# Splitting the first token tile's attention on ScalarE and GpSimd during the last step, with reordered loads, stacking and final sum

A Trainium2 kernel in raw Bass, reviewed for correctness before it was run.

## The reference

~~~python
import numpy as np
import jax
import jax.numpy as jnp
def _softmax(x, axis=-1):
    return jax.nn.softmax(x, axis=axis)
def _gelu(x):
    return jax.nn.gelu(x, approximate=True)
def _silu(x):
    return jax.nn.silu(x)
def _sigmoid(x):
    return jax.nn.sigmoid(x)
def _layernorm(x, axis=-1, eps=1e-05):
    m = jnp.mean(x, axis=axis, keepdims=True)
    v = jnp.var(x, axis=axis, keepdims=True)
    return (x - m) / jnp.sqrt(v + eps)
def _scatter_add(tgt, idx, src, axis=0):
    return tgt.at[idx].add(src)
def _segment_sum(src, seg, n):
    return jax.ops.segment_sum(src, seg, n)
kernel_name = 'mk_xattn_seq_d1_seqx_r4_1aaac0'
def setup_inputs(seed: int=0):
    np.random.seed(seed)
    _w = jnp.asarray
    def _rec_inputs():
        import jax
        import jax.numpy as jnp
        _rk = jax.random.key(seed)
        x = -0.000125 + 0.9999 * jax.random.normal(jax.random.fold_in(_rk, 1), (2, 512, 1024), jnp.float32)
        _lenS = 512 - jax.random.randint(jax.random.fold_in(_rk, 7), (2,), 0, max(1, 512 // 4) + 1, jnp.int32)
        _lenS2 = 1024 - jax.random.randint(jax.random.fold_in(_rk, 8), (2,), 0, max(1, 1024 // 4) + 1, jnp.int32)
        _ctx_4096P = jax.random.normal(jax.random.fold_in(_rk, 11), (2, 16, 1024), jnp.float32)
        _ctx_4096c = jax.random.dirichlet(jax.random.fold_in(_rk, 511), 0.3 * jnp.ones((16,), jnp.float32), (2, 1024))
        _ctx_4096t = jnp.einsum('bsk,bkd->bsd', _ctx_4096c, _ctx_4096P)
        _ctx_4096t = _ctx_4096t * jax.lax.rsqrt(jnp.mean(jnp.square(_ctx_4096t)) + 1e-12) * 0.953939
        ctx_4096 = 0.000227908 + 0.99994 * (_ctx_4096t + 0.3 * jax.random.normal(jax.random.fold_in(_rk, 611), (2, 1024, 1024), jnp.float32))
        _validS = jnp.arange(512)[None, :] < _lenS[:, None]
        _validS2 = jnp.arange(1024)[None, :] < _lenS2[:, None]
        _causal = jnp.tril(jnp.ones((512, 512), dtype=bool))
        mask_BxS2_bf1 = jnp.ones((2, 1024), dtype=bool)
        return (x, ctx_4096, mask_BxS2_bf1)
    x, ctx_4096, mask_BxS2_bf1 = _rec_inputs()
    def _L0_xattn_setup():
        import jax, jax.numpy as jnp
        import numpy as np
        HIDDEN = 1024
        HEADS = 32
        HEAD_DIM = HIDDEN // HEADS
        LN_EPS = 1e-05
        def _split_heads(x):
            B, S, _ = x.shape
            return x.reshape(B, S, HEADS, HEAD_DIM).transpose(0, 2, 1, 3)
        key = jax.random.key(seed)
        ks = jax.random.split(key, 7)
        B, S, SLOTS = (2, 1024, 128)
        hidden_states = jax.random.normal(ks[0], (B, S, HIDDEN), dtype=jnp.float32)
        memory_keys = jax.random.normal(ks[1], (B, SLOTS, HIDDEN), dtype=jnp.float32)
        memory_values = jax.random.normal(ks[2], (B, SLOTS, HIDDEN), dtype=jnp.float32)
        attention_mask = jnp.ones((B, SLOTS), dtype=jnp.bool_)
        Wq = jax.random.normal(ks[3], (HIDDEN, HIDDEN), dtype=jnp.float32) / np.sqrt(HIDDEN)
        Wout = jax.random.normal(ks[4], (HIDDEN, HIDDEN), dtype=jnp.float32) / np.sqrt(HIDDEN)
        ln_gamma = jnp.ones((HIDDEN,), dtype=jnp.float32)
        ln_beta = jnp.zeros((HIDDEN,), dtype=jnp.float32)
        return dict(hidden_states=hidden_states, memory_keys=memory_keys, memory_values=memory_values, attention_mask=attention_mask, Wq=Wq, Wout=Wout, ln_gamma=ln_gamma, ln_beta=ln_beta)
    _L0_xattn_all = _L0_xattn_setup()
    _L0_xattn_in = {k: v for k, v in _L0_xattn_all.items() if k in ('Wq', 'Wout', 'ln_gamma', 'ln_beta')}
    del _L0_xattn_all
    return {'x': x, 'ctx_4096': ctx_4096, 'mask_BxS2_bf1': mask_BxS2_bf1, 'L0_xattn_Wq': _L0_xattn_in['Wq'], 'L0_xattn_Wout': _L0_xattn_in['Wout'], 'L0_xattn_ln_gamma': _L0_xattn_in['ln_gamma'], 'L0_xattn_ln_beta': _L0_xattn_in['ln_beta']}
def reference(x, ctx_4096, mask_BxS2_bf1, L0_xattn_Wq, L0_xattn_Wout, L0_xattn_ln_gamma, L0_xattn_ln_beta):
    import jax
    import jax.numpy as jnp
    def _L0_xattn_ref(hidden_states, memory_keys, memory_values, attention_mask, Wq, Wout, ln_gamma, ln_beta):
        import jax, jax.numpy as jnp
        import numpy as np
        HIDDEN = 1024
        HEADS = 32
        HEAD_DIM = HIDDEN // HEADS
        LN_EPS = 1e-05
        def _split_heads(x):
            B, S, _ = x.shape
            return x.reshape(B, S, HEADS, HEAD_DIM).transpose(0, 2, 1, 3)
        residual = hidden_states
        mu = jnp.mean(hidden_states, axis=-1, keepdims=True)
        var = jnp.var(hidden_states, axis=-1, keepdims=True)
        x = (hidden_states - mu) * jax.lax.rsqrt(var + LN_EPS) * ln_gamma + ln_beta
        Q = _split_heads(x @ Wq.T)
        K = _split_heads(memory_keys)
        V = _split_heads(memory_values)
        scale = HEAD_DIM ** (-0.5)
        scores = jnp.einsum('bhsd,bhtd->bhst', Q, K) * scale
        mask = attention_mask[:, None, None, :]
        scores = jnp.where(mask, scores, -jnp.inf)
        probs = jax.nn.softmax(scores, axis=-1)
        attn = jnp.einsum('bhst,bhtd->bhsd', probs, V)
        B, _, S, _ = attn.shape
        attn = attn.transpose(0, 2, 1, 3).reshape(B, S, HIDDEN)
        out = attn @ Wout.T
        return residual + out
    x = _L0_xattn_ref(x, ctx_4096, ctx_4096, mask_BxS2_bf1, L0_xattn_Wq, L0_xattn_Wout, L0_xattn_ln_gamma, L0_xattn_ln_beta)
    return x
_drawn_inputs = setup_inputs
def setup_inputs(seed=0):
    import zlib
    import numpy as np
    out = dict(_drawn_inputs(seed))
    spreads = {'L0_xattn_ln_gamma': (1.0, 0.2), 'L0_xattn_ln_beta': (0.0, 0.364)}
    factors = {}
    for name, (base, spread) in spreads.items():
        noise = np.random.default_rng([zlib.crc32(name.encode()), seed]).standard_normal(out[name].shape)
        drawn = base * np.exp(spread * noise) if base else spread * noise
        out[name] = jnp.asarray(drawn.astype(out[name].dtype))
    for name, factor in factors.items():
        out[name] = (out[name] * factor).astype(out[name].dtype)
    return out
~~~

## The kernel before

This version passed the check below.

Parts that the change does not touch are left out, as marked.

~~~python
import numpy as np
import concourse.bass as bass
from concourse import mybir
F32 = mybir.dt.float32
F32R = mybir.dt.float32r
BF16 = mybir.dt.bfloat16
U8 = mybir.dt.uint8
ALU = mybir.AluOpType
ACT = mybir.ActivationFunctionType
BATCH, S, HID = 2, 512, 1024
T = 1024
HD = 32
P = 128
HPG = P // HD
GROUPS = HID // P
STEPS = GROUPS * BATCH
TOK = BATCH * S
TOK_TILES = TOK // P
KCH = HID // P
TT = T // P
ST = S // P
RING = 4
MASK = 3 * HD
BIAS = MASK + 1
ROWS = BIAS + 2
SCALE = float(HD) ** -0.5
W_IN = [1, 0] + [g % 2 for g in range(2, GROUPS)]
EPS = 1e-5
BIG = 1.75 * 2.0 ** 127
POOL_TILES = (0, 1, 2, 4, 5, 6)
ADDS = len(POOL_TILES) - 1
SUM_SLOT = 1
FIRST_DIRECT = min(set(range(TT)) - set(POOL_TILES))
DVE_T = 32
STACKED = 2 * HPG * 16
M_ITEMS = HPG * ST
WOUT_BLOCKS = HID // P
SUMS_AT = (2, 5, 7)
LAST_SUMS_AT = (2, 3, 4)
PROJECTED = [0, 2, 3, 1] + list(range(4, STEPS))
# ... lines 41 to 48 left out
FIRST_STEP = [
# ... lines 50 to 58 left out
STEP = [
# ... lines 60 to 68 left out
def is_first(n):
    return isinstance(n, int) and n == 0
def items_of(n):
    items = [([i for i in with_01 if n + i[1] < STEPS], [i for i in with_23 if n + i[1] < STEPS])
             for with_01, with_23 in (FIRST_STEP if n == 0 else STEP)]
    if n == STEPS - 2:
        items[TT - 1] = (wout(0), wout(1))
    if n == STEPS - 1:
        items = [([], []) for _ in range(TT)]
        for o, tt in zip(range(2, WOUT_BLOCKS), (1, 2, 3, 5, 6, 7)):
            items[tt] = ([], wout(o))
# ... lines 80 to 86 left out
WITH_GROUP = [with_group(0, 0, 0), with_group(1, 0, 2), with_group(2, 2, 4), with_group(3, 6, 3), with_group(4, 9, 3),
              with_group(5, 12, 3), with_group(6, 15, 1), [("bias", 0), ("keys", 1)]]
ORDER = [("wq", 0), ("keys", 0)] + [i for items in WITH_GROUP for i in items]
BUFFER = {item: at % 2 for at, item in enumerate(ORDER)}
FIRST_PARITY = len(ORDER) % 2
BEFORE = 3 + M_ITEMS
BEFORE_1 = BEFORE + vector_items(FIRST_STEP)
PER_STEP = vector_items(STEP)
STEP_PARITY = (FIRST_PARITY + len(flat(FIRST_STEP))) % 2
def vector_freed(n):
    return BEFORE_1 + PER_STEP * (n - 1)
VECTOR_FREED_LAST = vector_freed(STEPS - 2) + vector_items(items_of(STEPS - 2))
VECTOR_FREED_ALL = VECTOR_FREED_LAST + vector_items(items_of(STEPS - 1))
LAST_PARITY = (STEP_PARITY + len(flat(items_of(STEPS - 2)))) % 2
def build(nc, x, ctx, mask, wq, wout, gamma, beta, out):
    def sb(name, shape, dt):
        return nc.alloc_sbuf_tensor(name, shape, dt)
    ident = sb("ident", [P, P], F32)
    ones = sb("ones", [P, HD], F32)
    QA = sb("QA", [P, STEPS, S], F32)
    R = sb("R", [P, RING * HPG * (T + S)], F32R)
    KSZ, QSZ = HPG * T, HPG * S
    q_at = {2: RING * KSZ, 3: RING * KSZ + QSZ, 1: RING * KSZ + 2 * QSZ, 0: RING * KSZ + 3 * QSZ}
    KS = [R[:, r * KSZ:(r + 1) * KSZ].rearrange("p (h t) -> p h t", h=HPG) for r in range(RING)]
    QS = [R[:, q_at[r]:q_at[r] + QSZ].rearrange("p (h s) -> p h s", h=HPG) for r in range(RING)]
# ... lines 112 to 119 left out
    AH = [at.rearrange("p (g n) -> p g n", g=GROUPS) for at in (R[:, q_at[2]:q_at[2] + HID], KTh[:, :])]
    AL = [at.rearrange("p (g n) -> p g n", g=GROUPS) for at in (R[:, q_at[2] + HID:q_at[2] + 2 * HID], KTl[:, :])]
    C = [sb(f"C{r}", [P, TT, P], F32) for r in range(RING)]
    WR = [C[i][:, :, :].rearrange("p a c -> p (a c)") for i in range(2)]
    YT = [C[3][:, 4 * i:4 * i + 4, :].rearrange("p a c -> p (a c)") for i in range(2)]
    PR = sb("PR", [P, RING, HPG, S], F32)
    XS = PR[:, :, :, :].rearrange("p a b c -> p (a b c)").rearrange("p (t c) -> p t c", t=TOK_TILES)
    acc = sb("acc", [P, HPG, S], F32)
    WS = [acc[:, 2 * g:2 * g + 2, :].rearrange("p a b -> p (a b)") for g in range(2)]
    QT = sb("QT", [P, 2, S], F32R)
# ... lines 130 to 135 left out
    mx = sb("mx", [P, 2, (ST - 1) * HPG + P], F32)
    onesrow = QA[0:2, STEPS - 8:STEPS - 4, :]
    maskadd = QA[0:BATCH, STEPS - 4:STEPS - 2, :].rearrange("p n s -> p (n s)")
    maskrow = rsum[0:BATCH, 0:T // 4].bitcast(U8)
    SPARE = 100
# ... lines 141 to 149 left out
    GAM, BET = 0, 32
    MX = [nc.alloc_psum_tensor(f"MX{i}", [P, T], F32) for i in range(2)]
    SX = [nc.alloc_psum_tensor(f"SX{i}", [P, S], F32) for i in range(2)]
    PV = nc.alloc_psum_tensor("PV", [P, S], F32)
    SM = nc.alloc_psum_tensor("SM", [P, S], F32)
    QP = [PV, SM]
# ... lines 156 to 174 left out
    gate = sem("gate")
    pv_done, pv_copied, sums_done, rsum_done, attn_done = (
        sem("pv_done"), sem("pv_copied"), sem("sums_done"), sem("rsum_done"), sem("attn_done"))
    wo_in = [sem(f"wo_in{g}") for g in range(2)]
    wo_ready, wo_hi = sem("wo_ready"), sem("wo_hi")
    xr_in = [sem(f"xr_in{q}") for q in range(2)]
    ah_done, al_done, o_ready, o_added = sem("ah_done"), sem("al_done"), sem("o_ready"), sem("o_added")
    out_in = [sem(f"out_in{q}") for q in range(2)]
    ctx_v = ctx.rearrange("b (t p) (g c) -> p b t g c", p=P, c=P)
# ... lines 184 to 186 left out
    wo_v = wout.rearrange("(g p) c -> p g c", p=P)
    QAt = QA[:, :, :].rearrange("p (g b) s -> p g (b s)", b=BATCH)
    FIRST_ROWS, LATER_ROWS = 16 * 5, 16 * 3
    LOOPS = STEPS // RING - 1
    APART = range(LOOPS * RING + 1, STEPS)
    with nc.Block() as block:
        @block.sync
        def _(sp):
            def load_values(r, b, g):
                sp.dma_start(C[r][:, :, :], ctx_v[:, b, :, bass.ds(g, 1), :].rearrange("p t a c -> p t (a c)")).then_inc(c_in[r], 16)
            def load_wq(par, g):
                sp.dma_start(WS[par], wq_v[:, bass.ds(g, 1), :].rearrange("p a c -> p (a c)")).then_inc(w_in[par], 16)
            for t in range(ST):
                sp.dma_start(XS[:, t, :], xt_v[:, t, :]).then_inc(x_in[t], 16)
            load_values(0, 0, 0)
            load_wq(0, 0)
            for t in range(ST, TOK_TILES):
                sp.dma_start(XS[:, t, :], xt_v[:, t, :]).then_inc(x_in[t], 16)
            load_wq(1, 1)
            load_values(1, 1, 0)
            load_values(2, 0, 1)
            def key_rows(r):
                for h in range(HPG):
                    own = slice(h * HD, (h + 1) * HD)
                    sp.dma_start(KS[r][0:2 * HD, h, :].bitcast(F32),
                                 KTh[own, :].bitcast(F32).unsqueeze(1).to_broadcast([HD, 2, T])).then_inc(keys_in, 16)
                    sp.dma_start(KS[r][2 * HD:3 * HD, h, :].bitcast(F32), KTl[own, :].bitcast(F32)).then_inc(keys_in, 16)
            def query_rows(r):
                for h in range(HPG):
                    own = slice(h * HD, (h + 1) * HD)
                    sp.dma_start(QS[r][0:2 * HD, h, :].bitcast(F32), QT[own, :, :].bitcast(F32)).then_inc(queries_in, 16)
                    sp.dma_start(QS[r][2 * HD:3 * HD, h, :].bitcast(F32), QTh[own, :].bitcast(F32)).then_inc(queries_in, 16)
            def keys_split(n):
                sp.wait_ge(kt_hi, n + 1)
                sp.wait_ge(kt_lo, n + 1)
            def queries_split(n):
                sp.wait_ge(qt_hi, n + 1)
                sp.wait_ge(qt_lo, n + 1)
            def stack(n, u):
                keys_split(n)
                key_rows(u % RING)
                queries_split(n)
                query_rows(u % RING)
            def bias_rows(n, u):
                r = u % RING
                sp.wait_ge(bt_lo, n + 1)
                sp.dma_start(QS[r][BIAS:BIAS + 1, :, :].bitcast(F32), BTh[:, :].bitcast(F32)).then_inc(bias_in, 16)
                sp.dma_start(QS[r][BIAS + 1:ROWS, :, :].bitcast(F32), BTl[:, :].bitcast(F32)).then_inc(bias_in, 16)
            def fixed_rows():
                sp.wait_ge(onesrow_ready, 1)
                sp.wait_ge(mask_ready, 1)
                for b, row in enumerate((MASK, SPARE)):
                    sp.dma_start(KS[0][row:row + 1, :, :].bitcast(F32),
                                 maskadd[b:b + 1, :].unsqueeze(1).to_broadcast([1, HPG, T])).then_inc(rows_in[0], 16)
                sp.dma_start(QS[0][MASK:BIAS, :, :].bitcast(F32), onesrow[0:1, :, :]).then_inc(rows_in[0], 16)
                for half in range(2):
                    hs = slice(2 * half, 2 * half + 2)
                    sp.dma_start(KS[0][BIAS:ROWS, hs, :].rearrange("p h t -> p (h t)").bitcast(F32),
                                 onesrow.rearrange("p n s -> p (n s)")).then_inc(rows_in[0], 16)
            def later_rows(r):
                row = (MASK, SPARE)[r % BATCH]
                sp.dma_start(KS[r][MASK:BIAS, :, :].bitcast(F32), KS[0][row:row + 1, :, :].bitcast(F32)).then_inc(rows_in[r], 16)
                sp.dma_start(KS[r][BIAS:ROWS, :, :].bitcast(F32), KS[0][BIAS:ROWS, :, :].bitcast(F32)).then_inc(rows_in[r], 16)
                sp.dma_start(QS[r][MASK:BIAS, :, :].bitcast(F32), QS[0][MASK:BIAS, :, :].bitcast(F32)).then_inc(rows_in[r], 16)
            def next_wq(par, g):
                sp.wait_ge(wt_ready, g + 1)
                load_wq(par, g + 2)
            keys_split(0)
            key_rows(0)
            fixed_rows()
            next_wq(0, 0)
            next_wq(1, 1)
            queries_split(0)
            query_rows(0)
            with sp.Fori(1, GROUPS // 2 - 1) as i:
                for g in range(2):
                    next_wq(g, 2 * i + g)
            bias_rows(0, 0)
            sp.wait_ge(q_done, BATCH * GROUPS - 1)
            keys_split(1)
            key_rows(1)
            queries_split(1)
            sp.wait_ge(q_done, BATCH * GROUPS)
            query_rows(1)
            sp.wait_ge(rows_in[0], FIRST_ROWS)
            for r in range(1, RING):
                later_rows(r)
            load_values(3, 1, 1)
            stack(2, 2)
            bias_rows(1, 1)
            def step(n, u, g, values, stacks, bias):
                if stacks:
                    stack(n + 2, u + 2)
                if values:
                    sp.wait_ge(pv_done, n)
                    load_values((u + 3) % RING, (u + 3) % BATCH, g)
                if bias:
                    bias_rows(n + 1, u + 1)
            with sp.Fori(0, LOOPS) as j:
                for u in range(1, RING + 1):
                    step(RING * j + u, u, 2 * j + (u + 3) // BATCH, True, True, True)
            for n in APART:
                if n == STEPS - 2:
                    for g in range(2):
                        sp.wait_ge(pv_done, n - 1 + g)
                        sp.dma_start(WR[g], wo_v[:, g, :]).then_inc(wo_in[g], 16)
                step(n, n % RING, (n + 3) // BATCH, n + 3 < STEPS, n + 2 < STEPS, n + 1 < STEPS)
            with sp.Fori(0, WOUT_BLOCKS // 2 - 1) as i:
                for g in range(2):
                    sp.wait_ge(wo_ready, 2 * i + g + 1)
                    sp.dma_start(WR[g], wo_v[:, bass.ds(2 * i + g + 2, 1), :].rearrange("p a c -> p (a c)")).then_inc(wo_in[g], 16)
            sp.wait_ge(sums_done, STEPS)
            for q in range(2):
                sp.dma_start(XS[:, q, :], xt_v[:, q, :]).then_inc(xr_in[q], 16)
            def store(t, q):
                sp.wait_ge(o_added, 2 * t + 2)
                sp.dma_start(out_v[:, bass.ds(t, 1), :].rearrange("p a c -> p (a c)"), XS[:, 2 + q, :]).then_inc(out_in[q], 16)
            with sp.Fori(0, TOK_TILES // 2 - 1) as i:
                for q in range(2):
                    t = 2 * i + q
                    store(t, q)
                    sp.dma_start(XS[:, q, :], xt_v[:, bass.ds(t + 2, 1), :].rearrange("p a c -> p (a c)")).then_inc(xr_in[q], 16)
            store(TOK_TILES - 2, 0)
            for half in range(2):
                cs = slice(half * S, (half + 1) * S)
                sp.wait_ge(o_added, 2 * TOK_TILES - 1 + half)
                sp.dma_start(out_v[:, TOK_TILES - 1, cs], XS[:, 3, cs]).then_inc(out_in[1], 16)
            sp.wait_ge(out_in[0], 16 * TOK_TILES // 2)
            sp.wait_ge(out_in[1], 16 * (TOK_TILES // 2 + 1))
        @block.gpsimd
        def _(pool):
            pool.sem_inc(attn_done, 1)
            nc.gpsimd.memset(aux[:, :], 0.0).then_inc(const_done, 1)
            nc.gpsimd.memset(ident[:, :], 0.0).then_inc(const_done, 1)
            nc.gpsimd.memset(ones[:, :], 1.0).then_inc(const_done, 1)
            pool.wait_ge(const_done, 3)
            nc.gpsimd.affine_select(out=ident[:, :], in_=ident[:, :], compare_op=ALU.not_equal, fill=1.0,
                                    base=0, pattern=[[-1, P]], channel_multiplier=1).then_inc(const_done, 1)
            nc.gpsimd.memset(mx[:, :, :], 0.0).then_inc(const_done, 1)
            nc.gpsimd.memset(onesrow, 1.0).then_inc(onesrow_ready, 1)
            pool.sem_inc(pool_used, ADDS)
            def normalise(n):
                pool.wait_ge(pv_copied, n + 1)
                pool.wait_ge(rsum_done, n + 1)
                pool.sem_inc(gate, 1)
                at = QA[:, bass.ds(n, 1), :].rearrange("p a s -> p (a s)")
                nc.gpsimd.tensor_tensor(at, at, rsum[:, :], ALU.mult).then_inc(attn_done, 1)
            def add_probs(n, k):
                first, tt = POOL_TILES[0], POOL_TILES[k + 1]
                if k == 0:
                    if not is_first(n):
                        pool.wait_ge(sums_done, n)
                else:
                    pool.wait_ge(pool_used, ADDS * n + ADDS + k)
                pool.wait_ge(exp_done, 2 + TT * HPG * n + HPG * (tt + 1))
                a = PR[:, first % RING, :, :] if k == 0 else acc[:, :, :]
                nc.gpsimd.tensor_tensor(acc[:, :, :], a, PR[:, tt % RING, :, :], ALU.add).then_inc(pool_used, 1)
            def step(n, last=False):
                for k in range(ADDS):
                    add_probs(n, k)
                    if last and k == ADDS - 2:
                        normalise(n - 1)
                if not is_first(n) and not last:
                    normalise(n - 1)
            step(0)
            with pool.Fori(0, LOOPS) as j:
                for u in range(1, RING + 1):
                    step(RING * j + u)
            for n in APART:
                step(n, n == STEPS - 1)
            normalise(STEPS - 1)
        @block.scalar
        def _(act):
            act.wait_ge(const_done, 1)
            act.dma_start(aux[GAM:GAM + KCH, :], gamma.rearrange("(k p) -> k p", p=P)).then_inc(aux_in, 16)
            act.dma_start(aux[BET:BET + KCH, :], beta.rearrange("(k p) -> k p", p=P)).then_inc(aux_in, 16)
            act.dma_start(maskrow, mask).then_inc(mask_in, 16)
            def deviations(b):
                act.wait_ge(var_ready, b + 1)
                ts = slice(b * ST, (b + 1) * ST)
                nc.scalar.activation(sd[:, ts], veps[:, ts], ACT.Sqrt).then_inc(sd_ready, 1)
            def normalised(t):
                act.wait_ge(norm_ready, t // ST + 1)
                nc.scalar.activation(XS[:, t, :], XS[:, t, :], ACT.Identity, scale=rstd[:, t:t + 1],
                                     bias=nmr[:, t:t + 1]).then_inc(xn_ready, 1)
            def scaled(i):
                k = i % KCH
                act.wait_ge(xt_ready, i + 1)
                if i >= 2:
                    act.wait_ge(xt_split, i - 1)
                nc.scalar.activation(YT[i % 2], SX[i % 2][:, :], ACT.Identity, scale=cols[:, GAM + k:GAM + k + 1],
                                     bias=cols[:, BET + k:BET + k + 1]).then_inc(y_ready, 1)
            def key_high(n, par):
                act.wait_ge(kt_ready, n + 1)
                if not is_first(n):
                    act.wait_ge(keys_in, STACKED * n)
                nc.scalar.activation(KTh[:, :], MX[par][:, :], ACT.Copy).then_inc(kt_hi, 1)
            deviations(0)
            for t in range(ST):
                normalised(t)
            def wt_high(g):
                act.wait_ge(wt_ready, g + 1)
                nc.scalar.activation(WTh[W_IN[g]], MX[BUFFER["wq", g]][:, :], ACT.Copy).then_inc(wt_hi, 1)
            key_high(0, BUFFER["keys", 0])
            act.wait_ge(cols_ready, 1)
            scaled(0)
            wt_high(0)
# ... lines 394 to 398 left out
            def q_copy(n, step_of):
                act.wait_ge(q_done, n + 1)
                nc.scalar.activation(QA[:, step_of, :], QP[step_of % BATCH][:, :], ACT.Copy).then_inc(q_copied, 1)
            def bias_high(n, par):
                act.wait_ge(bt_ready, n + 1)
                if not is_first(n):
                    act.wait_ge(bias_in, 32 * n)
                nc.scalar.activation(BTh[:, :], MX[par][0:HPG, 0:S], ACT.Copy).then_inc(bt_hi, 1)
            act.sem_inc(q_copied, 2)
            act.wait_ge(keys_in, STACKED)
            wt_high(1)
            scaled(KCH)
# ... lines 411 to 414 left out
            for n in range(1, 2 * BATCH):
                if n == 2 * BATCH - 1:
                    act.wait_ge(q_done, 2 * BATCH - 1)
                    wt_high(2)
                q_copy(n, PROJECTED[n])
            act.wait_ge(rows_in[0], FIRST_ROWS)
            for g in range(2, GROUPS):
                if g + 1 < GROUPS:
                    act.wait_ge(q_done, BATCH * g)
                    wt_high(g + 1)
                else:
                    bias_high(0, BUFFER["bias", 0])
                    act.wait_ge(q_done, BATCH * g)
                    nc.scalar.activation(warm[:, :], cols[:, 0:1], ACT.Exp)
                    key_high(1, BUFFER["keys", 1])
                for b in range(BATCH):
                    q_copy(BATCH * g + b, BATCH * g + b)
            def exps(n, u, tt, pair):
                for h in (2 * pair, 2 * pair + 1):
                    q = TT * HPG * n + HPG * tt + h
                    if h == 0:
                        act.wait_ge(tile_used, TT * n + tt + 1)
                        old, m = (tt - RING, n) if tt >= RING else (tt + RING, n - 1)
                        if old in POOL_TILES:
                            act.wait_ge(pool_used, ADDS * m + ADDS + max(POOL_TILES.index(old), 1))
                    act.wait_ge(scores_ready, q + 1)
                    nc.scalar.activation(PR[:, tt % RING, h, :], SX[h % 2][:, :], ACT.Exp, scale=SCALE).then_inc(exp_done, 1)
            act.sem_inc(exp_done, 2)
            def pv_copy(n):
                act.wait_ge(pv_done, n + 1)
                nc.scalar.activation(QA[:, bass.ds(n, 1), :].rearrange("p a s -> p (a s)"), PV[:, :], ACT.Copy).then_inc(pv_copied, 1)
            def high_and_bias(n, items, at):
                for kind, a, i in items:
                    if kind == "keys":
                        key_high(n + a, at % 2)
                    if kind == "bias":
                        bias_high(n + a, at % 2)
                    at += 1
                return at
            def step(n, u, items, at, first=False):
                for tt in range(TT):
                    exps(n, u, tt, 0)
                    if tt == 0 and not first:
                        pv_copy(n - 1)
                    at = high_and_bias(n, items[tt][0], at)
                    exps(n, u, tt, 1)
                    at = high_and_bias(n, items[tt][1], at)
            step(0, 0, FIRST_STEP, FIRST_PARITY, first=True)
            with act.Fori(0, LOOPS) as j:
                for u in range(1, RING + 1):
                    step(RING * j + u, u, STEP, STEP_PARITY)
            for n in APART:
                step(n, n % RING, items_of(n), STEP_PARITY)
            pv_copy(STEPS - 1)
        @block.vector
        def _(dve):
            links = [0]
            def link(ins):
                links[0] += 1
                ins.then_inc(chain, 1)
                dve.wait_ge(chain, links[0])
            def statistics(b):
                ts = slice(b * ST, (b + 1) * ST)
                for t in range(b * ST, (b + 1) * ST):
                    dve.wait_ge(x_in[t], 16)
                    for half in range(2):
                        ins = nc.vector.bn_stats(stats[:, t, half, :], XS[:, t, half * S:(half + 1) * S])
                link(ins)
                for t in range(b * ST, (b + 1) * ST):
                    ins = nc.vector.bn_aggr(mv[:, t, :], stats[:, t, :, :].rearrange("p a b -> p (a b)"))
                link(ins)
                nc.vector.tensor_scalar(veps[:, ts], mv[:, ts, 1], EPS, None, ALU.add).then_inc(var_ready, 1)
            def norm_factors(b):
                ts = slice(b * ST, (b + 1) * ST)
                dve.wait_ge(sd_ready, b + 1)
                link(nc.vector.reciprocal(rstd[:, ts], sd[:, ts]))
                link(nc.vector.tensor_tensor(newt[:, ts], rstd[:, ts], rstd[:, ts], ALU.mult))
                link(nc.vector.tensor_tensor(newt[:, ts], newt[:, ts], veps[:, ts], ALU.mult))
                link(nc.vector.tensor_scalar(newt[:, ts], newt[:, ts], -0.5, 1.5, ALU.mult, ALU.add))
                link(nc.vector.tensor_tensor(rstd[:, ts], rstd[:, ts], newt[:, ts], ALU.mult))
                nc.vector.scalar_tensor_tensor(nmr[:, ts], mv[:, ts, 0], -1.0, rstd[:, ts], ALU.mult, ALU.mult).then_inc(norm_ready, 1)
            def split_x(i):
                b, k = divmod(i, KCH)
                dve.wait_ge(y_ready, i + 1)
                link(nc.vector.tensor_copy(XTh[b][:, k, :], YT[i % 2]))
                nc.vector.tensor_tensor(XTl[b][:, k, :], YT[i % 2], XTh[b][:, k, :].bitcast(F32), ALU.subtract).then_inc(xt_split, 1)
            def key_low(n, par):
                dve.wait_ge(kt_hi, n + 1)
                nc.vector.tensor_tensor(KTl[:, :], MX[par][:, :], KTh[:, :].bitcast(F32), ALU.subtract).then_inc(kt_lo, 1)
                dve.wait_ge(kt_lo, n + 1)
                dve.sem_inc(mx_freed, 1)
            def w_low(g):
                dve.wait_ge(wt_hi, g + 1)
                nc.vector.tensor_tensor(WTl[W_IN[g]], MX[BUFFER["wq", g]][:, :], WTh[W_IN[g]].bitcast(F32), ALU.subtract).then_inc(wt_lo, 1)
            statistics(0)
            norm_factors(0)
# ... lines 511 to 524 left out
            def split_queries(n):
# ... lines 526 to 529 left out
                dve.wait_ge(qt_hi, n + 1)
                nc.vector.tensor_tensor(QTl, q, QTh.bitcast(F32), ALU.subtract).then_inc(qt_lo, 1)
            def maximum(n, u, i, par):
                h, st = divmod(i, ST)
# ... lines 534 to 537 left out
            def bias_low(n, par):
                dve.wait_ge(bt_hi, n + 1)
                nc.vector.tensor_tensor(BTl[:, :], MX[par][0:HPG, 0:S], BTh[:, :].bitcast(F32), ALU.subtract).then_inc(bt_lo, 1)
                dve.wait_ge(bt_lo, n + 1)
                dve.sem_inc(mx_freed, 1)
            def invert_sums(n, part):
                if part == 0:
                    dve.wait_ge(sums_done, n + 1)
                    dve.wait_ge(attn_done, 1 + n)
                    nc.vector.transpose(rsum[:, :], SM[:, :]).then_inc(sums_turned, 1)
                if part == 1:
# ... lines 549 to 566 left out
            def wout_parts(o, par):
# ... lines 568 to 572 left out
                nc.vector.tensor_tensor(WOl[half][:, :, n:n + P], src, WOh[half][:, :, n:n + P].bitcast(F32),
                                        ALU.subtract).then_inc(mx_freed, 1)
            def step(n, u, items, at, sums_at=SUMS_AT, first=False):
                for tt in range(TT):
                    if tt in sums_at and not first:
                        invert_sums(n - 1, sums_at.index(tt))
                    for kind, a, i in items[tt][0] + items[tt][1]:
                        if kind == "keys":
                            if a == 2:
                                split_queries(n + a)
                            key_low(n + a, at % 2)
                        if kind == "bias":
                            bias_low(n + a, at % 2)
                        if kind == "wout":
                            wout_parts(i, at % 2)
                        if kind == "max":
                            maximum(n + a, u + a, i, at % 2)
                        at += 1
            step(0, 0, FIRST_STEP, FIRST_PARITY, first=True)
            with dve.Fori(0, LOOPS) as j:
                for u in range(1, RING + 1):
                    n = RING * j + u
                    step(n, u, STEP, STEP_PARITY)
            for n in APART[:-1]:
                step(n, n % RING, items_of(n), STEP_PARITY)
            n = STEPS - 1
            step(n, n % RING, items_of(n), LAST_PARITY, LAST_SUMS_AT)
            def split_attn(t, q):
                src = QAt[:, :, bass.ds(t * P, P)]
                nc.vector.tensor_copy(AH[q][:, :, :], src).then_inc(ah_done, 1)
                dve.wait_ge(ah_done, t + 1)
                nc.vector.tensor_tensor(AL[q][:, :, :], src, AH[q][:, :, :].bitcast(F32), ALU.subtract).then_inc(al_done, 1)
            def add_residual(t, i, q, stored=True):
                dve.wait_ge(xr_in[q], 16 * (i + 1))
                if stored:
                    dve.wait_ge(out_in[q], 16 * i)
                for half in range(2):
                    dve.wait_ge(o_ready, 2 * t + half + 1)
                    cs = slice(half * S, (half + 1) * S)
                    nc.vector.tensor_tensor(XS[:, 2 + q, cs], XS[:, q, cs], MX[q][:, cs], ALU.add).then_inc(o_added, 1)
            dve.wait_ge(attn_done, STEPS)
            split_attn(0, 0)
            split_attn(1, 1)
            for part in range(3):
                invert_sums(STEPS - 1, part)
            for q in range(2):
                add_residual(q, 0, q, stored=False)
                split_attn(q + 2, q)
            dve.wait_ge(attn_done, 1 + STEPS)
            with dve.Fori(1, TOK_TILES // 2 - 1) as i:
                for q in range(2):
                    add_residual(2 * i + q, i, q)
                    split_attn(2 * i + q + 2, q)
            for q in range(2):
                add_residual(TOK_TILES - 2 + q, TOK_TILES // 2 - 1, q)
        @block.tensor
        def _(pe):
            pe.wait_ge(const_done, 5)
            def wt_transposes(g):
                pe.wait_ge(w_in[g % 2], 16 * (g // 2 + 1))
                for k in range(KCH):
                    ins = nc.tensor.transpose(MX[BUFFER["wq", g]][:, k * P:(k + 1) * P], WS[g % 2][:, k * P:(k + 1) * P], ident[:, :])
                ins.then_inc(wt_ready, 1)
            def keys_item(n, u, par, loads):
                pe.wait_ge(c_in[u % RING], 16 * loads)
                for t in range(TT):
                    ins = nc.tensor.transpose(MX[par][:, t * P:(t + 1) * P], C[u % RING][:, t, :], ident[:, :])
                ins.then_inc(kt_ready, 1)
            pe.wait_ge(aux_in, 32)
            nc.tensor.transpose(SM[:, 0:P], aux[:, :], ident[:, :]).then_inc(aux_t, 1)
            keys_item(0, 0, BUFFER["keys", 0], 1)
            def transpose_x(i):
                b, k = divmod(i, KCH)
# ... lines 646 to 651 left out
            def project(g, b, chunks=range(KCH)):
                ops = [(WTh, XTh), (WTl, XTh), (WTh, XTl)]
                for k in chunks:
                    for o, (w, v) in enumerate(ops):
                        ins = nc.tensor.matmul(QP[b][:, :], w[W_IN[g]][:, k * P:(k + 1) * P], v[b][:, k, :],
                                               start=(k == 0 and o == 0), stop=(k == KCH - 1 and o == 2))
                if KCH - 1 in chunks:
                    ins.then_inc(q_done, 1)
# ... lines 660 to 700 left out
            def scores(n, u, tt, h):
                q = TT * HPG * n + HPG * tt + h
                if tt == 0 and h == 0:
                    pe.wait_ge(bias_in, 32 * (n + 1))
                pe.wait_ge(exp_done, q + 1)
# ... lines 706 to 712 left out
            def values(n, u, tt):
                pe.wait_ge(exp_done, 2 + TT * HPG * n + HPG * (tt + 1))
                if tt == 0 and not is_first(n):
                    pe.wait_ge(pv_copied, n)
                for h in range(HPG):
                    ins = nc.tensor.matmul(PV[h * HD:(h + 1) * HD, :], C[u % RING][:, tt, h * HD:(h + 1) * HD],
                                           PR[:, tt % RING, h, :], start=(tt == 0), stop=(tt == TT - 1), skip_group_check=True)
                if tt == TT - 1:
                    ins.then_inc(pv_done, 1)
                if tt in POOL_TILES:
                    ins.then_inc(tile_used, 1)
            def direct_sum(n, tt):
                if tt not in POOL_TILES:
# ... lines 726 to 731 left out
                    ins.then_inc(tile_used, 1)
            def last_sum(n):
                pe.wait_ge(pool_used, ADDS * n + 2 * ADDS)
                sum_probs(lambda h: acc[:, h, :], False, True).then_inc(sums_done, 1)
            def before_step_0(at):
# ... lines 737 to 774 left out
            def step(n, u, items, at, loads, freed, first=False):
                last_kind = None
                for tt in range(TT):
                    def mx_item(kind, a, i):
                        nonlocal at, freed, last_kind
# ... lines 780 to 786 left out
                        else:
                            if first and i == 0:
                                pe.wait_ge(rows_in[a], LATER_ROWS)
                            max_item(n + a, u + a, i, at % 2)
# ... lines 791 to 798 left out
                    elif not first:
                        values(n - 1, u + RING - 1, TT - 1)
                    for item in with_01:
                        mx_item(*item)
# ... lines 803 to 806 left out
                    if tt >= 1:
                        direct_sum(n, tt - 1)
                    elif not first:
                        direct_sum(n - 1, TT - 1)
                    if tt == SUM_SLOT and not first:
                        last_sum(n - 1)
                    for item in with_23[1:]:
                        mx_item(*item)
            step(0, 0, FIRST_STEP, FIRST_PARITY, 1, BEFORE, first=True)
            pe.wait_ge(rows_in[RING - 1], LATER_ROWS)
            with pe.Fori(0, LOOPS) as j:
                for u in range(1, RING + 1):
                    n = RING * j + u
                    step(n, u, STEP, STEP_PARITY, j + 1 + (u + 2) // RING, vector_freed(n))
            for n in APART[:-1]:
                step(n, n % RING, items_of(n), STEP_PARITY, (n + 2) // RING + 1, vector_freed(n))
            n = STEPS - 1
            step(n, n % RING, items_of(n), LAST_PARITY, None, VECTOR_FREED_LAST)
            values(n, n % RING, TT - 1)
            direct_sum(n, TT - 1)
            def project_out(q, half):
                cs = slice(half * S, (half + 1) * S)
                ops = [(AH, WOh), (AL, WOh), (AH, WOl)]
                for g in range(GROUPS):
                    for o, (a, w) in enumerate(ops):
                        ins = nc.tensor.matmul(MX[q][:, cs], a[q][:, g, :], w[half][:, g, :],
                                               start=(g == 0 and o == 0), stop=(g == GROUPS - 1 and o == 2))
                ins.then_inc(o_ready, 1)
            pe.wait_ge(mx_freed, VECTOR_FREED_ALL - 1)
            pe.wait_ge(al_done, 1)
            project_out(0, 0)
            last_sum(STEPS - 1)
            pe.wait_ge(mx_freed, VECTOR_FREED_ALL)
            project_out(0, 1)
            pe.wait_ge(al_done, 2)
            project_out(1, 0)
            project_out(1, 1)
            with pe.Fori(1, TOK_TILES // 2) as i:
                for q in range(2):
                    pe.wait_ge(al_done, 2 * i + q + 1)
                    project_out(q, 0)
                    project_out(q, 1)
_INS = ["x", "ctx_4096", "mask_BxS2_bf1", "L0_xattn_Wq", "L0_xattn_Wout", "L0_xattn_ln_gamma", "L0_xattn_ln_beta"]
def kernel(**inputs):
    import numpy as _np
    import concourse.bacc as _bacc
    from concourse import mybir as _mybir
    from concourse.bass_utils import run_bass_kernel_spmd as _run
    nc = _bacc.Bacc("TRN2", target_bir_lowering=False, num_devices=1)
    arrays, args = {}, []
    for name in _INS:
        a = _np.ascontiguousarray(inputs[name])
        if a.dtype == _np.bool_:
            a = a.view(_np.uint8)
        arrays[f"in_{name}"] = a
        args.append(nc.dram_tensor(f"in_{name}", a.shape, _mybir.dt.from_np(a.dtype), kind="ExternalInput").ap())
    out = nc.dram_tensor("out_0", (BATCH, S, HID), F32, kind="ExternalOutput").ap()
    build(nc, *args, out)
    r = _run(nc, [arrays], core_ids=[0])
    return r.results[0]["out_0"]
~~~

## The change

The change starts the output projection sooner. During the last attention step ScalarE rounds token tile 0 of the attention result into `AH[0]`, and GpSimd subtracts to form `AL[0]`, so VectorE begins its tail with tile 1. TensorE projects both halves of tile 0 before it closes the last probability sum. On the sync queue, value loads go out ahead of the key and query stacking, and the query-split waits come before the key-split waits.

~~~diff
--- before.py
+++ after.py
@@ -222,11 +222,11 @@
             def queries_split(n):
                 sp.wait_ge(qt_hi, n + 1)
                 sp.wait_ge(qt_lo, n + 1)
             def stack(n, u):
+                queries_split(n)
                 keys_split(n)
                 key_rows(u % RING)
-                queries_split(n)
                 query_rows(u % RING)
             def bias_rows(n, u):
                 r = u % RING
                 sp.wait_ge(bt_lo, n + 1)
@@ -274,13 +274,13 @@
             load_values(3, 1, 1)
             stack(2, 2)
             bias_rows(1, 1)
             def step(n, u, g, values, stacks, bias):
-                if stacks:
-                    stack(n + 2, u + 2)
                 if values:
                     sp.wait_ge(pv_done, n)
                     load_values((u + 3) % RING, (u + 3) % BATCH, g)
+                if stacks:
+                    stack(n + 2, u + 2)
                 if bias:
                     bias_rows(n + 1, u + 1)
             with sp.Fori(0, LOOPS) as j:
                 for u in range(1, RING + 1):
@@ -343,10 +343,14 @@
                 nc.gpsimd.tensor_tensor(acc[:, :, :], a, PR[:, tt % RING, :, :], ALU.add).then_inc(pool_used, 1)
             def step(n, last=False):
                 for k in range(ADDS):
                     add_probs(n, k)
-                    if last and k == ADDS - 2:
+                    if last and k == ADDS - 4:
                         normalise(n - 1)
+                    if last and k == ADDS - 3:
+                        pool.wait_ge(ah_done, 1)
+                        nc.gpsimd.tensor_tensor(AL[0][:, :, :], QAt[:, :, 0:P], AH[0][:, :, :].bitcast(F32),
+                                                ALU.subtract).then_inc(al_done, 1)
                 if not is_first(n) and not last:
                     normalise(n - 1)
             step(0)
             with pool.Fori(0, LOOPS) as j:
@@ -450,16 +454,21 @@
                     if kind == "bias":
                         bias_high(n + a, at % 2)
                     at += 1
                 return at
+            def first_attn_high():
+                act.wait_ge(attn_done, STEPS)
+                nc.scalar.activation(AH[0][:, :, :], QAt[:, :, 0:P], ACT.Copy).then_inc(ah_done, 1)
             def step(n, u, items, at, first=False):
                 for tt in range(TT):
                     exps(n, u, tt, 0)
                     if tt == 0 and not first:
                         pv_copy(n - 1)
                     at = high_and_bias(n, items[tt][0], at)
                     exps(n, u, tt, 1)
                     at = high_and_bias(n, items[tt][1], at)
+                    if isinstance(n, int) and n == STEPS - 1 and tt == TT // 2:
+                        first_attn_high()
             step(0, 0, FIRST_STEP, FIRST_PARITY, first=True)
             with act.Fori(0, LOOPS) as j:
                 for u in range(1, RING + 1):
                     step(RING * j + u, u, STEP, STEP_PARITY)
@@ -609,10 +618,8 @@
                 for half in range(2):
                     dve.wait_ge(o_ready, 2 * t + half + 1)
                     cs = slice(half * S, (half + 1) * S)
                     nc.vector.tensor_tensor(XS[:, 2 + q, cs], XS[:, q, cs], MX[q][:, cs], ALU.add).then_inc(o_added, 1)
-            dve.wait_ge(attn_done, STEPS)
-            split_attn(0, 0)
             split_attn(1, 1)
             for part in range(3):
                 invert_sums(STEPS - 1, part)
             for q in range(2):
@@ -834,11 +841,11 @@
                 ins.then_inc(o_ready, 1)
             pe.wait_ge(mx_freed, VECTOR_FREED_ALL - 1)
             pe.wait_ge(al_done, 1)
             project_out(0, 0)
-            last_sum(STEPS - 1)
             pe.wait_ge(mx_freed, VECTOR_FREED_ALL)
             project_out(0, 1)
+            last_sum(STEPS - 1)
             pe.wait_ge(al_done, 2)
             project_out(1, 0)
             project_out(1, 1)
             with pe.Fori(1, TOK_TILES // 2) as i:
~~~

## The check

The check is the build for the chip, then a run in the instruction-level simulator with its race detector on. The run must end, and the outputs must be finite and agree with the reference within bounds. The ways it can end:

A. it passes
B. a data race: two accesses to the same memory (SBUF, PSUM or DRAM) that nothing orders, a PSUM bank conflict among them
C. a semaphore race: a wait that different increments can meet, or an increment or clear that is not ordered with a wait and can change what the wait sees
D. deadlock or hang: instructions wait on each other for ever, whether the build finds the cycle, the simulator stops, or the run times out
E. NaN or inf turns up in an output or on the way
F. wrong values: finite, but they differ from the reference by more than the check allows
G. a read of memory that was never written or still holds another tile's data, or an access out of bounds
H. the build refuses the kernel: no space, an operand or instruction that the hardware rules do not allow, or a check of the builder such as low-precision accumulation
I. the chip stops the program with an error

## The review, before the run

**Sync queue.** In `step`, `load_values` still sits behind `sp.wait_ge(pv_done, n)`, so `C[(u+3)%RING]` is overwritten only after `values(n-1)`. TensorE reaches `pv_done` = n using stacks and bias rows issued in sync step n-1, so waiting earlier closes no cycle. In `stack`, VectorE runs `split_queries(n + a)` before `key_low(n + a, ...)`, so the query waits are met before `kt_lo`. Safe.

**Progress through the last step.** ScalarE stops after tt=4 at `act.wait_ge(attn_done, STEPS)`. `attn_done` is 1 from the initial `sem_inc` plus one per `normalise`, so 16 means `normalise(14)` is done. GpSimd now runs that after k=1.
- It needs `pv_copied` 15, given by ScalarE at tt=0.
- It needs `rsum_done` 15, given by VectorE at tt=2, 3 and 4 (`LAST_SUMS_AT`).
- VectorE needs `wout` blocks 2 to 4 and `last_sum(14)`, all of which TensorE issues by tt=3.

GpSimd's k=2 add needs only the exps of tile 4, issued before the stop. No deadlock.

**Moved `last_sum(15)`.** `project_out(0, 0)` and `(0, 1)` use `MX[0]`, while the open sum is in `SM`, a different bank. VectorE frees every MX item before it reaches `invert_sums(15, 0)`. The `XS` reload over `PR` still waits for `sums_done` 16. Safe.

**`AH[0]`/`AL[0]` storage.** Together they fill `QS[2]`, 2048 columns, last read by `scores(14)`. ScalarE has consumed those scores before step 15. Tile 0 reads `QA[:, 2g, 0:128]`, so `pv_copy(15)` and `normalise(15)` on `QA[:, 15, :]` do not overlap it.

**Removed wait before `split_attn(1, 1)`.** This copy reads step 14 of `QA`. `invert_sums(14, 0)` orders it only after `attn_done` 15, one short. A longer chain covers the gap:
- ScalarE passes `attn_done` 16 before the exps of tt=5 to 7.
- `scores(15, ..., 7, 0)` waits for exp (6, 2).
- TensorE issues the `wout(7)` transposes after that, and VectorE consumes them before the split.

Closed by transitivity.

**`ah_done`.** It now has two writers, ScalarE first and VectorE second. The same chain puts ScalarE's increment before VectorE's, because ScalarE completes in order. GpSimd's `pool.wait_ge(ah_done, 1)` therefore always means `AH[0]` is written.

**`al_done`, the place that deserves the least trust.** VectorE alone used to raise it, in tile order. Now GpSimd raises it for `AL[0]`, and VectorE raises it at the end of `split_attn(1, 1)` for `AL[1]`. TensorE gates `project_out(0, 0)` with `pe.wait_ge(al_done, 1)`, and either increment meets that.

Nothing found orders GpSimd's increment first. `split_attn(1, 1)` waits only for `ah_done` 2, which comes from ScalarE and VectorE themselves. The work in front of it depends on GpSimd only through:
- `pool_used` ≥ 82 at tt=6, meaning adds k=0 and k=1;
- `attn_done` 16.

The `AL[0]` subtraction comes after both of these and after k=2. The first thing to cover it is `pool_used` 85 in `last_sum(15)`. That now follows `project_out(0, 1)` on TensorE, and VectorE waits on it only after `split_attn(1, 1)`.

If GpSimd runs late, VectorE takes `al_done` from 0 to 1 and TensorE reads `AL[0]` while it still holds query rows or a partial result. Rough timing favours GpSimd. From the end of tt=4, k=2 takes about 4.5 µs and the subtraction a little over 2 µs, while VectorE still has three tiles of exps and `wout` work ahead. The numbers would probably come out right, but only timing orders the two increments. `al_done` ≥ 2 and later waits are sound, since by then both have arrived.

**Operands and numerics.** The split formula is unchanged. ScalarE already writes float32r through `Copy`. A GpSimd float32r output is new in the lines shown, which is a small build risk.

Chances: A 14%, B 11%, C 67%, D 2%, E 0.5%, F 2%, G 1%, H 2%, I 0.5%.

Forecast: C

## The result

The version failed with a semaphore race.

~~~text
SemaphoreRace: DVE (I-2775) increments semaphore 170:al_done from 1 to 2 and is not ordered after PE (I-5520)'s wait for it >= 1, which can be met by Pool (I-724) (incremented it to 1) and also by this update: on hardware the wait may pass after either.
~~~

## The repair

A later version passed the same check. Against the failing version:

~~~diff
--- before.py
+++ after.py
@@ -613,18 +613,19 @@
                 nc.vector.tensor_tensor(AL[q][:, :, :], src, AH[q][:, :, :].bitcast(F32), ALU.subtract).then_inc(al_done, 1)
             def add_residual(t, i, q, stored=True):
                 dve.wait_ge(xr_in[q], 16 * (i + 1))
                 if stored:
                     dve.wait_ge(out_in[q], 16 * i)
                 for half in range(2):
                     dve.wait_ge(o_ready, 2 * t + half + 1)
                     cs = slice(half * S, (half + 1) * S)
                     nc.vector.tensor_tensor(XS[:, 2 + q, cs], XS[:, q, cs], MX[q][:, cs], ALU.add).then_inc(o_added, 1)
+            dve.wait_ge(al_done, 1)
             split_attn(1, 1)
             for part in range(3):
                 invert_sums(STEPS - 1, part)
             for q in range(2):
                 add_residual(q, 0, q, stored=False)
                 split_attn(q + 2, q)
             dve.wait_ge(attn_done, 1 + STEPS)
             with dve.Fori(1, TOK_TILES // 2 - 1) as i:
                 for q in range(2):
~~~

## Why

**The fault.** `al_done` was raised by VectorE alone and became a count shared by two engines, with nothing ordering the two. Before the change, `split_attn(0, 0)` and `split_attn(1, 1)` ran on VectorE in that order. The value 1 therefore meant that `AL[0]` was written, and 2 meant that `AL[1]` was written as well.

The change drops `split_attn(0, 0)` and gives tile 0's subtraction to GpSimd, with `ALU.subtract).then_inc(al_done, 1)` writing `AL[0]`. VectorE still raises the same semaphore at the end of `split_attn(1, 1)`, for `AL[1]`. TensorE still gates tile 0 with `pe.wait_ge(al_done, 1)` before `project_out(0, 0)`, which reads both `AH[0]` and `AL[0]`. A count of 1 no longer says which half exists.

**How the message arises.** The instructions can be matched to the code.
- "Pool (I-724)" is GpSimd's only increment of `al_done`.
- "DVE (I-2775)", taking it from 1 to 2, is VectorE's first increment, in `split_attn(1, 1)`.
- "PE (I-5520)" is the only wait on it for 1.

The simulated run had GpSimd first, but nothing requires that order.
- Within `split_attn(1, 1)`, `dve.wait_ge(ah_done, t + 1)` asks for 2. ScalarE's copy and VectorE's own copy supply that.
- VectorE waits directly for `attn_done` 15 in `invert_sums(14, 0)`; GpSimd's work after that reaches it through ScalarE and TensorE. The latest GpSimd events it depends on are `attn_done` 16 and `pool_used` 82. In GpSimd's order the subtraction comes after both, behind the k=2 add.
- The first covering event that another engine waits for, `al_done` itself aside, is `pool_used` 85 (5 * 15 + 10), which `last_sum(STEPS - 1)` waits for. On TensorE that comes after the wait at fault, and VectorE learns of it only in `invert_sums(STEPS - 1, part)`, after `split_attn(1, 1)`.

**The repair.** One line, `dve.wait_ge(al_done, 1)` in front of `split_attn(1, 1)`. VectorE has not touched `al_done` at that point, so only GpSimd can meet this wait. VectorE's increment then always comes second, and any value of 1 or more implies that `AL[0]` is written.

This cures the fault and does not merely silence the check. VectorE's increment may still land before or after TensorE's wait, but the wait can no longer pass without GpSimd's data. It adds no cycle, because GpSimd's subtraction needs ScalarE's `ah_done` and nothing that VectorE does from `split_attn(1, 1)` on. The repaired version passed.

**What is unrelated.** The repair leaves the reordered sync queue, the earlier `normalise(n - 1)` and the moved `last_sum(STEPS - 1)` as they were. The move did not open the gap, since `last_sum` stood after `pe.wait_ge(al_done, 1)` in the old order too. Restoring `dve.wait_ge(attn_done, STEPS)` would not close it: 16 is reached at `normalise(14)`, before the subtraction.

**Not settled.** `ah_done` also gained a second writer. The new line puts VectorE's `ah_done` increment behind GpSimd's subtraction as well. The passing run therefore does not show whether the longer chain through ScalarE and TensorE would have satisfied the checker alone. A separate semaphore for GpSimd's tile, with the later `al_done` waits lowered by one, should also remove this race, but would leave `ah_done` resting on that chain (not run).

## On a chip

It could do harm: if VectorE finished first, TensorE could read `AL[0]` while it still held old data, such as query rows, or a partial result, and the outputs of token tile 0 could then be wrong without any error. This rests on the code, on the tool's words "on hardware the wait may pass after either", and on the Trainium skill's "Trainium Architecture — The Big Picture", which says that engines run in parallel and synchronise only through semaphores. No chip run is shown, and the simulated run had GpSimd first.

## The review in hindsight

The review forecast the right letter and named the semaphore, both incrementing engines and the wait. The deciding step was to ask which GpSimd events VectorE had already seen before `split_attn(1, 1)`. It counted `pool_used` 82 and `attn_done` 16, and placed the subtraction after both in GpSimd's order. It then found the first covering event that another engine waits for, `pool_used` 85, too late on both TensorE and VectorE. It also declined to accept the favourable timing estimate as an ordering.

One phrase is true but can mislead: "That now follows `project_out(0, 1)` on TensorE". It can be read as saying that moving `last_sum` mattered. In the old order `last_sum(STEPS - 1)` already followed `pe.wait_ge(al_done, 1)` and `project_out(0, 0)`, so the gap would exist without the move.

## What to carry to other kernels

When one of several increments of a counting semaphore moves to another engine, program order stops giving the count its meaning. For every wait on it, check whether a different set of increments could reach the same value. For each new writer, find the last of its events that the other writer has provably waited for, and compare that with the increment's place in the order in which that writer's work completes; code order does not give this for DMAs or for increments that a sequencer makes by itself. The repair makes the second writer wait for the first one's increment, at a value the second could not have reached alone; otherwise look for an existing chain that covers it. Likely timing is not an order.
